# A change to a kernel

A Trainium2 kernel in Tile for eight cores. Each change is traced through the code before it is run; then its result is given, and at the end why.

## The inputs

From the reference program:

~~~python
kernel_name = 'mk_cond_seq_d2_seqx_r4_335717'
~~~

The reference program's inputs, by name, type and shape, before any split over the cores:

~~~text
x: bfloat16 [4, 512, 256]
cond_2048: bfloat16 [4, 512]
mask_BxSx1_fk1: bfloat16 [4, 512, 1]
mask_BxS_ff1: bfloat16 [4, 512]
L0_cond_ln_w: bfloat16 [256]
L0_cond_ln_b: bfloat16 [256]
L0_cond_Wq: bfloat16 [256, 256]
L0_cond_bq: bfloat16 [256]
L0_cond_Wk: bfloat16 [256, 256]
L0_cond_bk: bfloat16 [256]
L0_cond_Wv: bfloat16 [256, 256]
L0_cond_bv: bfloat16 [256]
L0_cond_W_emb: bfloat16 [512, 512]
L0_cond_b_emb: bfloat16 [512]
L0_cond_ln2_w: bfloat16 [256]
L0_cond_ln2_b: bfloat16 [256]
L0_cond_W_out: bfloat16 [256, 256]
L0_cond_b_out: bfloat16 [256]
L1_cond_norm_w: bfloat16 [256]
L1_cond_norm_b: bfloat16 [256]
L1_cond_q_w: bfloat16 [256, 256]
L1_cond_q_b: bfloat16 [256]
L1_cond_k_w: bfloat16 [256, 256]
L1_cond_k_b: bfloat16 [256]
L1_cond_v_w: bfloat16 [256, 256]
L1_cond_v_b: bfloat16 [256]
L1_cond_emb_w: bfloat16 [512, 512]
L1_cond_emb_b: bfloat16 [512]
L1_cond_sb_norm_w: bfloat16 [256]
L1_cond_sb_norm_b: bfloat16 [256]
L1_cond_out_w: bfloat16 [256, 256]
L1_cond_out_b: bfloat16 [256]
~~~

## The kernel

This version passes the check below.

~~~python
import concourse.bass as bass
from concourse import mybir
from concourse.libnrt import CoreAddress, get_dma_mask_from_physical
from concourse.replica_groups import logical_to_physical_core_id
BF = mybir.dt.bfloat16
F32 = mybir.dt.float32
ACTF = mybir.ActivationFunctionType
ALU = mybir.AluOpType
AX = mybir.AxisListType
PAIR = ("core_a", "core_b")
SHIFT = 40.0
RLO, RHI = 1e-30, 1e20
def input_shard_spec():
    return {
        "x": (PAIR, "hbm", None),
        "cond_2048": (PAIR, None),
        "mask_BxSx1_fk1": (PAIR, "hbm", None),
        "mask_BxS_ff1": (PAIR, "hbm"),
    }
def _phys(arm, rank):
    return logical_to_physical_core_id(arm.logical - arm.logical % 8 + rank, arm.node_id_4)
def _route(arm, rank):
    dst = _phys(arm, rank)
    a = CoreAddress.from_physical(dst)
    mask = get_dma_mask_from_physical(_phys(arm, arm.logical % 8), dst)
    return dict(pid=a.pnc, routing_id=a.rid, dma_engine_mask=mask)
def _to_rank0_total(arm):
    dst = _phys(arm, 0)
    return sum(bin(get_dma_mask_from_physical(_phys(arm, r), dst)).count("1") for r in range(8))
def kernel(tc, ins, outs):
    with tc.sbuf_pool(name="sb", bufs=1) as sb, tc.psum_pool(name="ps", bufs=1) as psp:
        _body(tc, ins, outs[0], sb, psp)
def _body(tc, ins, out, sb, psp):
    nc = tc.nc
    V, S, G, T = nc.vector, nc.scalar, nc.gpsimd, nc.tensor
    ET = mybir.EngineType
    count = [0]
    def sbt(shape, dt, name):
        return sb.tile(shape, dt, name=name, tag=name)
    def ps(bank, shape, dt=F32):
        count[0] += 1
        n = f"p{count[0]}"
        return psp.tile(shape, dt, name=n, tag=n, offset=bank * 2048)
    eb = sbt([128, 2, 4], F32, "eb")
    ap_ = sbt([128, 2, 128], BF, "ap")
    kp = sbt([128, 2, 2, 256], BF, "kp")
    ve = sbt([128, 4, 16, 17], BF, "ve")
    all0 = sbt([128, 8, 256], BF, "all0")
    all1 = sbt([128, 8, 256], BF, "all1")
    def col(name, n=2):
        t = sbt([128, n], BF, "c_" + name)
        nc.sync.dma_start(out=t[:], in_=ins[name].rearrange("(c p) -> p c", p=128))
        return t
    def row(name, n=256):
        t = sbt([128, n], BF, "r_" + name)
        nc.sync.dma_start(out=t[:], in_=ins[name].rearrange("(o n) -> o n", o=1).broadcast_to([128, n]))
        return t
    def wt(name, k=2, n=256):
        t = sbt([128, k, n], BF, "w_" + name)
        nc.sync.dma_start(out=t[:], in_=ins[name].rearrange("(c p) n -> p c n", p=128))
        return t
    x = sbt([128, 2, 256], BF, "x")
    nc.sync.dma_start(out=x[:], in_=ins["x"][0].rearrange("(t p) d -> p t d", p=128))
    lnw0 = col("L0_cond_ln_w")
    lnb0 = col("L0_cond_ln_b")
    cnd = sbt([128, 4], BF, "cnd")
    nc.sync.dma_start(out=cnd[:], in_=ins["cond_2048"][0].rearrange("(c p) -> p c", p=128))
    m0 = ins["mask_BxSx1_fk1"][0].rearrange("t o -> (t o)")
    mkb = sbt([128, 256], BF, "mkb")
    nc.sync.dma_start(out=mkb[:], in_=m0.rearrange("(o n) -> o n", o=1).broadcast_to([128, 256]))
    wk0 = wt("L0_cond_Wk")
    wq0 = wt("L0_cond_Wq")
    bq0 = row("L0_cond_bq")
    wv0 = wt("L0_cond_Wv")
    bv0 = row("L0_cond_bv")
    mkc0 = sbt([128, 2], BF, "mkc0")
    nc.sync.dma_start(out=mkc0[:], in_=m0.rearrange("(t p) -> p t", p=128))
    wemb0 = wt("L0_cond_W_emb", 4, 512)
    bemb0 = row("L0_cond_b_emb", 512)
    bout0 = row("L0_cond_b_out")
    ln2w0 = row("L0_cond_ln2_w")
    ln2b0 = row("L0_cond_ln2_b")
    wout0 = wt("L0_cond_W_out")
    lnw1 = col("L1_cond_norm_w")
    lnb1 = col("L1_cond_norm_b")
    wk1 = wt("L1_cond_k_w")
    wq1 = wt("L1_cond_q_w")
    qb1 = col("L1_cond_q_b")
    wv1 = wt("L1_cond_v_w")
    bv1 = row("L1_cond_v_b")
    mkc1 = sbt([128, 2], BF, "mkc1")
    nc.sync.dma_start(out=mkc1[:], in_=ins["mask_BxS_ff1"][0].rearrange("(t p) -> p t", p=128))
    wemb1 = wt("L1_cond_emb_w", 4, 512)
    bemb1 = row("L1_cond_emb_b", 512)
    ln2w1 = row("L1_cond_sb_norm_w")
    ln2b1 = row("L1_cond_sb_norm_b")
    bout1 = row("L1_cond_out_b")
    wout1 = wt("L1_cond_out_w")
    ident = sbt([128, 128], BF, "ident")
    G.memset(ident[:], 0.0)
    G.affine_select(out=ident[:], in_=ident[:], compare_op=ALU.not_equal, fill=1.0, base=0,
                    pattern=[[-1, 128]], channel_multiplier=1)
    zero = sbt([128, 512], BF, "zero")
    V.memset(zero[:], 0.0)
    ones = sbt([128, 128], BF, "ones")
    V.memset(ones[:], 1.0)
    mhalf = sbt([128, 1], F32, "mhalf")
    V.memset(mhalf[:], -0.5)
    bdm = sbt([128, 128], F32, "bdm")
    V.memset(bdm[:], 0.0)
    ind = sbt([128, 4], BF, "ind")
    V.memset(ind[:], 0.0)
    for j in range(4):
        V.memset(bdm[32 * j:32 * j + 32, 32 * j:32 * j + 32], 1.0)
        V.memset(ind[32 * j:32 * j + 32, j:j + 1], 1.0)
    par = sbt([128, 2], F32, "par")
    for i in range(2):
        V.tensor_reduce(par[:, i:i + 1], ident[:].rearrange("p (a b c) -> p a b c", a=4, b=2)[:, :, i, :],
                        AX.XY, ALU.add)
    cc_cm = tc.collective(replica_groups=[list(range(8))],
                          shared_outs=[eb[:, 1, :], ap_[:], kp[:, 1], ve[:, 2:4], all0[:], all1[:]], sems=6)
    cc = cc_cm.__enter__()
    def exchange(dst, src, sem):
        for arm in tc.SwitchCoreId([ET.Pool], n=128):
            cc.remote_dma(dst, src, remote_sem=cc.sems[sem], **_route(arm, (arm.logical % 8) ^ 1))
        cc.wait_inc(cc.sems[sem], 16, acquire=[dst])
    def warm(bank, k, n=512):
        d = ps(bank, [128, 512])
        for _ in range(k):
            T.matmul(d[:, 0:n], zero[:, 0:128], zero[:, 0:n], start=True, stop=True)
    def tof(eng, c, n, name):
        t = sbt([128, n], F32, name)
        if eng is S:
            S.copy(t[:], c)
        else:
            eng.tensor_copy(t[:], c)
        return t
    class Stats:
        def __init__(self, src, name, pr=slice(0, 128)):
            self.src, self.pr = src, pr
            self.st = sbt([128, 6], F32, name + "st")
            self.mv = sbt([128, 2], F32, name + "mv")
            self.rs = sbt([128, 1], F32, name + "rs")
        def bn(self):
            V.bn_stats(self.st[self.pr], self.src)
            return self
        def aggr(self):
            V.bn_aggr(self.mv[self.pr], self.st[self.pr])
            return self
        def rstd(self):
            V.tensor_scalar(self.mv[self.pr, 1:2], self.mv[self.pr, 1:2], 1e-5, None, ALU.add)
            G.tensor_tensor(self.rs[self.pr], self.mv[self.pr, 1:2], mhalf[self.pr], ALU.pow)
            return self
        def __getitem__(self, i):
            return (self.mv, self.rs)[i][self.pr]
    def stats(src, name):
        return Stats(src, name).bn().aggr().rstd()
    def norm(dst, src, ms):
        V.tensor_scalar(dst, src, ms[0][:, 0:1], ms[1], ALU.subtract, ALU.mult)
    with tc.manual_schedule(engines={ET.PE, ET.Activation, ET.DVE, ET.Pool}):
        warm(7, 9)
        lw0 = tof(S, lnw0[:], 2, "lw0")
        lb0 = tof(S, lnb0[:], 2, "lb0")
        cth = sbt([128, 4], F32, "cth")
        sc = sbt([128, 4], BF, "sc")
        scb = sbt([128, 4, 128], BF, "scb")
        S.activation(cth[:], cnd[:], ACTF.Tanh, scale=0.5)
        mbb = sbt([128, 256], F32, "mbb")
        S.activation(mbb[:], mkb[:], ACTF.Copy, bias=-1e6, scale=1e6)
        def ln_T(srcs, w, b, dst, nm, filler):
            h = sbt([128, 2, 256], BF, nm + "h")
            ms = [stats(srcs[t], f"{nm}{t}") for t in range(2)]
            p = [[ps(2 * t + d, [128, 128], BF) for d in range(2)] for t in range(2)]
            for t in range(2):
                norm(h[:, t, :], srcs[t], ms[t])
                for d in range(2):
                    T.transpose(p[t][d][:], h[:, t, d * 128:(d + 1) * 128], ident[:])
                filler(t)
            for t in range(2):
                tk = slice(t * 128, (t + 1) * 128)
                V.tensor_scalar(dst[:, 0, tk], p[t][0][:], w[:, 0:1], b[:, 0:1], ALU.mult, ALU.add)
                S.activation(dst[:, 1, tk], p[t][1][:], ACTF.Identity, bias=b[:, 1:2], scale=w[:, 1:2])
        x0 = sbt([128, 2, 256], BF, "x0")
        ln_T([x[:, 0, :], x[:, 1, :]], lw0, lb0, x0, "l0", lambda t: warm(7, 1))
        def proj_tok(p, w, xs, t, brow):
            T.matmul(p, ident[:], brow[:], start=True, stop=False)
            for d in range(2):
                T.matmul(p, xs[:, d, t * 128:(t + 1) * 128], w[:, d, :], start=False, stop=d == 1)
        G.tensor_scalar(cth[:], cth[:], 1.0, 0.5, ALU.add, ALU.mult)
        G.tensor_tensor(sc[:], cth[:], cnd[:], ALU.mult)
        mk0 = tof(G, mkc0[:], 2, "mk0")
        G.tensor_copy(scb[:], sc[:].unsqueeze(2).broadcast_to([128, 4, 128]))
        pkT = [ps(4 + c, [128, 256]) for c in range(2)]
        for t in range(2):
            for c in range(2):
                for d in range(2):
                    T.matmul(pkT[c][:, t * 128:(t + 1) * 128], wk0[:, d, c * 128:(c + 1) * 128],
                             x0[:, d, t * 128:(t + 1) * 128], start=d == 0, stop=d == 1)
        pq = [ps(6 + t, [128, 256]) for t in range(2)]
        pv = [ps(t, [128, 256]) for t in range(2)]
        for t in range(2):
            proj_tok(pq[t][:], wq0, x0, t, bq0)
        for t in range(2):
            proj_tok(pv[t][:], wv0, x0, t, bv0)
        kT = sbt([128, 2, 256], F32, "kT")
        kmx = sbt([128, 2], F32, "kmx")
        ekT = sbt([128, 2, 256], BF, "ekT")
        for c in range(2):
            V.tensor_tensor_reduce(kT[:, c, :], pkT[c][:], mbb[:], 1.0, -3e38, ALU.add, ALU.max, kmx[:, c:c + 1])
            V.tensor_scalar(eb[:, 0, c:c + 1], kmx[:, c:c + 1], -1.0, None, ALU.mult)
            S.activation(ekT[:, c, :], kT[:, c, :], ACTF.Exp, bias=eb[:, 0, c:c + 1], scale=1.0,
                         accum_out=eb[:, 0, 2 + c:3 + c])
        exchange(eb[:, 1, :], eb[:, 0, :], 0)
        qmx = sbt([128, 2, 8], F32, "qmx")
        qs = sbt([128, 2, 8, 32], F32, "qs")
        qe = sbt([128, 2, 256], BF, "qe")
        def qsub(t):
            pqt = pq[t][:].rearrange("p (h d) -> p h d", d=32)
            V.tensor_reduce(qmx[:, t, :], pqt, AX.X, ALU.max)
            V.tensor_tensor(qs[:, t], pqt, qmx[:, t, :].unsqueeze(2).broadcast_to([128, 8, 32]), ALU.subtract)
        pke = [ps(2 + c, [128, 2, 128], BF) for c in range(2)]
        ke = sbt([128, 2, 2, 128], BF, "ke")
        vv = sbt([128, 2, 256], BF, "vv")
        for c in range(2):
            for t in range(2):
                T.transpose(pke[c][:, t, :], ekT[:, c, t * 128:(t + 1) * 128], ident[:])
        qsub(0)
        S.activation(vv[:, 0, :], pv[0][:], ACTF.Copy, scale=mk0[:, 0:1])
        V.tensor_copy(ke[:, 0], pke[0][:])
        S.copy(ke[:, 1], pke[1][:])
        S.activation(vv[:, 1, :], pv[1][:], ACTF.Copy, scale=mk0[:, 1:2])
        qsub(1)
        pc0 = ps(5, [128, 512])
        T.matmul(pc0[:], ident[:], bemb0[:], start=True, stop=False)
        for k in range(2):
            T.matmul(pc0[:], scb[:, k, :], wemb0[:, k, :], start=False, stop=False)
        pa = ps(4, [128, 2, 128])
        for g in range(2):
            for t in range(2):
                T.matmul(pa[:, g, :], ke[:, g, t, :], vv[:, t, g * 128:(g + 1) * 128], start=t == 0, stop=t == 1)
        for t in range(2):
            S.activation(qe[:, t, :], qs[:, t].rearrange("p h d -> p (h d)"), ACTF.Exp)
        ff = sbt([128, 2, 2], F32, "ff")
        tot = sbt([128, 2], F32, "tot")
        fs = sbt([128, 2, 2], F32, "fs")
        V.tensor_tensor(tot[:], eb[:, 0, 0:2], eb[:, 1, 0:2], ALU.min)
        V.tensor_tensor(ff[:], tot[:].unsqueeze(1).broadcast_to([128, 2, 2]), eb[:, :, 0:2], ALU.subtract)
        S.activation(ff[:], ff[:], ACTF.Exp)
        ao = sbt([128, 2, 128], BF, "ao")
        V.tensor_tensor(ao[:], pa[:], bdm[:].unsqueeze(1).broadcast_to([128, 2, 128]), ALU.mult)
        exchange(ap_[:], ao[:], 1)
        for k in range(2, 4):
            T.matmul(pc0[:], scb[:, k, :], wemb0[:, k, :], start=False, stop=k == 3)
        pqe = [ps(6 + g, [128, 256], BF) for g in range(2)]
        qeT = sbt([128, 2, 256], BF, "qeT")
        for g in range(2):
            for t in range(2):
                T.transpose(pqe[g][:, t * 128:(t + 1) * 128], qe[:, t, g * 128:(g + 1) * 128], ident[:])
        V.tensor_tensor(fs[:], ff[:], eb[:, :, 2:4], ALU.mult)
        V.tensor_tensor(tot[:], fs[:, 0, :], fs[:, 1, :], ALU.add)
        V.reciprocal(tot[:], tot[:])
        V.tensor_copy(qeT[:, 0, :], pqe[0][:])
        S.copy(qeT[:, 1, :], pqe[1][:])
        V.tensor_tensor(fs[:], ff[:], tot[:].unsqueeze(1).broadcast_to([128, 2, 2]), ALU.mult)
        pqs = ps(2, [128, 2, 2, 4])
        rq = sbt([128, 2, 2, 4], F32, "rq")
        for t in range(2):
            for g in range(2):
                T.matmul(pqs[:, t, g, :], qeT[:, g, t * 128:(t + 1) * 128], ind[:], start=True, stop=True)
        qT = sbt([128, 2, 2, 256], BF, "qT")
        for g in range(2):
            V.tensor_scalar(qT[:, 0, g, :], qeT[:, g, :], fs[:, 0, g:g + 1], None, ALU.mult)
        for g in range(2):
            V.tensor_scalar(qT[:, 1, g, :], qeT[:, g, :], fs[:, 1, g:g + 1], None, ALU.mult)
        V.reciprocal(rq[:], pqs[:])
        def cond_mm(wemb, bemb, bank):
            p = ps(bank, [128, 512])
            T.matmul(p[:], ident[:], bemb[:], start=True, stop=False)
            for k in range(4):
                T.matmul(p[:], scb[:, k, :], wemb[:, k, :], start=False, stop=k == 3)
            return p
        def cond_ab(p, w2, b2, nm):
            e = sbt([128, 512], F32, nm + "e")
            A = sbt([128, 256], F32, nm + "A")
            B = sbt([128, 256], F32, nm + "B")
            S.activation(e[:, 0:256], p[:, 0:256], ACTF.Copy, bias=1.0)
            S.copy(e[:, 256:512], p[:, 256:512])
            G.tensor_tensor(A[:], e[:, 0:256], w2[:], ALU.mult)
            G.tensor_tensor(B[:], e[:, 0:256], b2[:], ALU.mult)
            G.tensor_tensor(B[:], B[:], e[:, 256:512], ALU.add)
            return A, B
        xb = sbt([128, 2, 256], F32, "xb")
        for t in range(2):
            G.tensor_tensor(xb[:, t, :], x[:, t, :], bout0[:], ALU.add)
        AB0 = cond_ab(pc0, ln2w0, ln2b0, "e0")
        py = [ps(t, [128, 2, 128]) for t in range(2)]
        for t in range(2):
            T.matmul(py[t][:].rearrange("p g l -> p (g l)"), zero[:, 0:128], zero[:, 0:256], start=True, stop=False,
                     skip_group_check=True)
        for t in range(2):
            for g in range(2):
                T.matmul(py[t][:, g, :], qT[:, 0, g, t * 128:(t + 1) * 128], ao[:, g, :], start=False, stop=False,
                         skip_group_check=True)
        for t in range(2):
            for g in range(2):
                T.matmul(py[t][:, g, :], qT[:, 1, g, t * 128:(t + 1) * 128], ap_[:, g, :], start=False, stop=True,
                         skip_group_check=True)
        class StyleU:
            def __init__(self, y, AB, nm, pr=slice(0, 128)):
                self.y, self.AB, self.pr = y, AB, pr
                self.ms = Stats(y, nm, pr)
                self.za = sbt([128, 256], F32, nm + "za")
                self.u = sbt([128, 256], BF, nm + "u")
            def center(self):
                V.scalar_tensor_tensor(self.za[self.pr], self.y, self.ms[0][:, 0:1], self.AB[0][self.pr],
                                       ALU.subtract, ALU.mult)
                return self
            def finish(self):
                V.scalar_tensor_tensor(self.u[self.pr], self.za[self.pr], self.ms[1], self.AB[1][self.pr],
                                       ALU.mult, ALU.add)
                return self.u
        def style_u(y, AB, nm):
            su = StyleU(y, AB, nm)
            su.ms.bn().aggr().rstd()
            return su.center()
        def style_tr(u, banks):
            pp = [ps(b, [128, 2, 128], BF) for b in banks]
            for p in pp:
                for d in range(2):
                    T.transpose(p[:, d, :], u[:, d * 128:(d + 1) * 128], ident[:])
            return pp
        def style_th(pp, nm):
            th = sbt([128, 2, 128], F32, nm + "t")
            S.activation(th[:], pp[0][:], ACTF.Tanh, scale=0.5)
            return th
        def style_out(pp, th, wout, bank, nm):
            hT = sbt([128, 2, 128], BF, nm + "hT")
            V.scalar_tensor_tensor(hT[:], th[:], 1.0, pp[1][:], ALU.add, ALU.mult)
            po = ps(bank, [128, 256])
            for d in range(2):
                T.matmul(po[:], hT[:, d, :], wout[:, d, :], start=d == 0, stop=d == 1)
            return po
        def residual(dst, po, base):
            V.scalar_tensor_tensor(dst, po[:], 0.5, base, ALU.mult, ALU.add)
        x1 = sbt([128, 2, 256], F32, "x1")
        yn = sbt([128, 2, 256], F32, "yn")
        su = [StyleU(yn[:, t, :], AB0, f"s0{t}") for t in range(2)]
        def y_norm(t):
            V.tensor_tensor(yn[:, t, :].rearrange("p (h l) -> p h l", h=8),
                            py[t][:].rearrange("p g (h l) -> p (g h) l", h=4),
                            rq[:, t].rearrange("p g h -> p (g h)").unsqueeze(2).broadcast_to([128, 8, 32]), ALU.mult)
        y_norm(0)
        su[0].ms.bn()
        y_norm(1)
        su[0].ms.aggr().rstd()
        su[1].ms.bn()
        su[0].center()
        su[1].ms.aggr().rstd()
        su[0].finish()
        pp0 = style_tr(su[0].u, (2, 3))
        su[1].center()
        su[1].finish()
        pp1 = style_tr(su[1].u, (5, 6))
        th0 = style_th(pp0, "s00")
        th1 = style_th(pp1, "s01")
        po0 = style_out(pp0, th0, wout0, 4, "s00")
        po1 = style_out(pp1, th1, wout0, 7, "s01")
        pc1 = cond_mm(wemb1, bemb1, 0)
        residual(x1[:, 0, :], po0, xb[:, 0, :])
        lw1 = tof(G, lnw1[:], 2, "lw1")
        lb1 = tof(G, lnb1[:], 2, "lb1")
        mk1 = tof(G, mkc1[:], 2, "mk1")
        qbp = sbt([128, 2, 2], F32, "qbp")
        for c in range(2):
            for i in range(2):
                G.tensor_tensor(qbp[:, c, i:i + 1], qb1[:, c:c + 1], par[:, i:i + 1], ALU.mult)
        G.tensor_copy(ve[:, 0:2, :, 16], mkc1[:].unsqueeze(2).broadcast_to([128, 2, 16]))
        xo = sbt([128, 2, 256], BF, "xo")
        h1 = sbt([128, 2, 256], BF, "h1")
        pt = [[ps(b + d, [128, 128], BF) for d in range(2)] for b in (2, 5)]
        def l1_tr(t):
            for d in range(2):
                T.transpose(pt[t][d][:], h1[:, t, d * 128:(d + 1) * 128], ident[:])
        def l1_ev(t):
            tk = slice(t * 128, (t + 1) * 128)
            V.tensor_scalar(xo[:, 0, tk], pt[t][0][:], lw1[:, 0:1], lb1[:, 0:1], ALU.mult, ALU.add)
            S.activation(xo[:, 1, tk], pt[t][1][:], ACTF.Identity, bias=lb1[:, 1:2], scale=lw1[:, 1:2])
        m0_ = Stats(x1[:, 0, :], "l10").bn()
        residual(x1[:, 1, :], po1, xb[:, 1, :])
        m0_.aggr().rstd()
        m1_ = Stats(x1[:, 1, :], "l11").bn().aggr().rstd()
        AB1 = cond_ab(pc1, ln2w1, ln2b1, "e1")
        norm(h1[:, 0, :], x1[:, 0, :], m0_)
        l1_tr(0)
        norm(h1[:, 1, :], x1[:, 1, :], m1_)
        l1_ev(0)
        l1_tr(1)
        l1_ev(1)
        def proj_T(bank, w, c):
            p = ps(bank, [128, 256])
            for d in range(2):
                T.matmul(p[:], w[:, d, c * 128:(c + 1) * 128], xo[:, d, :], start=d == 0, stop=d == 1)
            return p
        qp = sbt([128, 2, 2, 256], BF, "qp")
        def q_dve(p, c, i):
            V.tensor_scalar(qp[:, c, i, :], p[:], par[:, i:i + 1], qbp[:, c, i:i + 1], ALU.mult, ALU.add)
        def q_act(p, c, i):
            S.activation(qp[:, c, i, :], p[:], ACTF.Identity, bias=qbp[:, c, i:i + 1], scale=par[:, i:i + 1])
        pq0 = proj_T(7, wq1, 0)
        pq0b = proj_T(1, wq1, 0)
        pk0 = proj_T(4, wk1, 0)
        pk1 = proj_T(2, wk1, 1)
        q_dve(pq0, 0, 0)
        q_act(pq0b, 0, 1)
        S.copy(kp[:, 0, 0, :], pk0[:])
        S.copy(kp[:, 0, 1, :], pk1[:])
        exchange(kp[:, 1], kp[:, 0], 2)
        pq1 = proj_T(1, wq1, 1)
        fin = [sbt([128, 256], BF, f"fin{n}") for n in range(2)]
        units = ([(n, 0, 0, g) for n in range(2) for g in range(4)] + [(0, 0, 1, g) for g in range(4)] +
                 [(0, 1, c, g) for c in range(2) for g in range(4)] + [(1, 0, 1, g) for g in range(4)] +
                 [(1, 1, c, g) for c in range(2) for g in range(4)])
        groups = [units[i:i + 3] for i in range(0, 32, 3)]
        yb = [ps(n, [128, 16, 17]) for n in range(2)]
        pend = []
        def qk(i):
            us = groups[i]
            p = ps(5 - 3 * (i % 2), [128, 3, 2, 2, 128])
            P = sb.tile([128, 3, 2, 2, 128], BF, name=f"P{i}", tag="P", bufs=3)
            for mt in range(2):
                for s_, (nt, kh, c, g) in enumerate(us):
                    T.matmul(p[:, s_, mt, :, :], kp[32 * g:32 * g + 32, kh, c, mt * 128:(mt + 1) * 128],
                             qp[32 * g:32 * g + 32, c, :, nt * 128:(nt + 1) * 128], start=True, stop=True,
                             tile_position=(32 * g, 0))
            S.activation(P[:, 0:len(us)], p[:, 0:len(us)], ACTF.Exp, bias=-SHIFT)
            return P
        def av(i, P):
            for s_, (nt, kh, c, g) in enumerate(groups[i]):
                for j in range(2):
                    h = 8 * c + 2 * g + j
                    for mt in range(2):
                        T.matmul(yb[nt][:, h, :], P[:, s_, mt, j, :], ve[:, 2 * kh + mt, h, :], start=False,
                                 stop=kh == 1 and mt == 1, skip_group_check=True)
        def yzero(nt):
            T.matmul(yb[nt][:].rearrange("p h l -> p (h l)"), zero[:, 0:128], zero[:, 0:272], start=True, stop=False,
                     skip_group_check=True)
        xb1 = sbt([128, 2, 256], F32, "xb1")
        y1 = sbt([128, 2, 256], F32, "y1")
        ry = sbt([128, 2, 16], F32, "ry")
        okt = sbt([128, 36], F32, "okt")
        flag = [sbt([1, 1], mybir.dt.int32, f"flag{nt}") for nt in range(2)]
        def range_ok(nt):
            lo = 16 - 16 * nt
            cl = sbt([128, 16], F32, f"cl{nt}")
            okr = sbt([128, 1], F32, f"okr{nt}")
            okb = sbt([128, 1], BF, f"okb{nt}")
            V.tensor_scalar(cl[:], ry[:, nt, :], RLO, RHI, ALU.max, ALU.min)
            if nt == 0:
                mm = sbt([128, 4], F32, "mm")
                V.tensor_tensor(mm[:], ve[:, :, 0, 16], ve[:, :, 0, 16], ALU.mult)
                V.tensor_tensor(okt[:, 32:36], mm[:], ve[:, :, 0, 16], ALU.is_equal)
            V.tensor_tensor(okt[:, lo:lo + 16], cl[:], ry[:, nt, :], ALU.is_equal)
            V.tensor_reduce(okr[:], okt[:, lo:36], AX.X, ALU.min)
            V.tensor_copy(okb[:], okr[:])
            return okb
        def flag_mm(okb, bank):
            pf = ps(bank, [1, 1])
            T.matmul(pf[:], okb[:], ones[:, 0:1], start=True, stop=True)
            return pf
        def set_flag(nt, pf):
            V.tensor_scalar(flag[nt][:], pf[:], 127.5, None, ALU.is_lt)
        def slow_path():
            mb = sbt([128, 4], F32, "mb")
            mh = sbt([128, 2, 4], BF, "mh")
            V.tensor_scalar(mb[:], ve[:, :, 0, 16], 1.0, 1e6, ALU.subtract, ALU.mult)
            V.tensor_copy(mh[:, 0], mb[:])
            V.tensor_tensor(mh[:, 1], mb[:], mh[:, 0], ALU.subtract)
            dg = sbt([128, 2, 4, 128], BF, "dg")
            pm = ps(7, [128, 512])
            for i in range(2):
                V.tensor_tensor(dg[:, i], ident[:].unsqueeze(1).broadcast_to([128, 4, 128]),
                                mh[:, i].unsqueeze(2).broadcast_to([128, 4, 128]), ALU.mult)
                T.matmul(pm[:], ones[:], dg[:, i].rearrange("p m n -> p (m n)"), start=i == 0, stop=i == 1)
            mbs = sbt([128, 512], F32, "mbs")
            V.tensor_copy(mbs[:], pm[:])
            mx = sbt([128, 2, 16], F32, "mx")
            for h in range(16):
                c, g, j = h // 8, h // 2 % 4, h % 2
                for nt in range(2):
                    pS = ps(2 + nt, [128, 512])
                    T.matmul(pS[:], qp[32 * g:32 * g + 32, c, j, nt * 128:(nt + 1) * 128],
                             kp[32 * g:32 * g + 32, :, c, :], start=True, stop=True, tile_position=(32 * g, 0))
                    sS = sb.tile([128, 512], F32, name=f"sS{h}{nt}", tag="sS", bufs=2)
                    V.tensor_tensor_reduce(sS[:], pS[:], mbs[:], 1.0, -3e38, ALU.add, ALU.max, mx[:, nt, h:h + 1])
            V.tensor_scalar(mx[:], mx[:], -1.0, None, ALU.mult)
            mxs = sbt([128, 2, 2, 16], BF, "mxs")
            V.tensor_copy(mxs[:, :, 0], mx[:])
            V.tensor_tensor(mxs[:, :, 1], mx[:], mxs[:, :, 0], ALU.subtract)
            pmt = ps(4, [32, 2, 128], BF)
            for nt in range(2):
                T.transpose(pmt[:, nt, :], mxs[:, nt].rearrange("p i h -> p (i h)"), ident[:])
            mT = sbt([32, 256], BF, "mT")
            V.tensor_copy(mT[:], pmt[:].rearrange("p t n -> p (t n)"))
            sel = sbt([32, 16], BF, "sel")
            V.tensor_tensor(sel[:], ident[0:32, 0:16], ident[0:32, 16:32], ALU.add)
            mr = sbt([32, 16, 256], BF, "mr")
            V.tensor_tensor(mr[:], mT[:].unsqueeze(1).broadcast_to([32, 16, 256]),
                            sel[:].unsqueeze(2).broadcast_to([32, 16, 256]), ALU.mult)
            vp = sbt([128, 4, 16, 32], BF, "vp")
            V.memset(vp[:], 0.0)
            V.memset(vp[:, :, :, 16], 1.0)
            V.tensor_copy(vp[:, :, :, 0:16], ve[:, :, :, 0:16])
            yT = sbt([128, 4, 256], BF, "yT")
            pyt = [ps(nt, [128, 4, 4, 32], BF) for nt in range(2)]
            for p in range(8):
                c, g, k = p // 4, p % 4, p % 2
                if k == 0:
                    pY = ps(5 + p // 2 % 2, [128, 512])
                for m in range(4):
                    kh, mt = m // 2, m % 2
                    pT = ps(2 + m % 2, [128, 512])
                    T.matmul(pT[:], kp[32 * g:32 * g + 32, kh, c, mt * 128:(mt + 1) * 128],
                             qp[32 * g:32 * g + 32, c, :, :].rearrange("p j n -> p (j n)"), start=True, stop=False,
                             tile_position=(32 * g, 0))
                    T.matmul(pT[:], ones[0:32, :], mr[:, 2 * p:2 * p + 2, :].rearrange("p j n -> p (j n)"),
                             start=False, stop=True, tile_position=(0, 0))
                    pe = sb.tile([128, 512], BF, name=f"pe{p}{m}", tag="pe", bufs=2)
                    S.activation(pe[:], pT[:], ACTF.Exp, bias=mb[:, m:m + 1])
                    T.matmul(pY[64 * k:64 * k + 64, :], vp[:, m, 2 * p:2 * p + 2, :].rearrange("p j l -> p (j l)"), pe[:],
                             start=m == 0, stop=m == 3, tile_position=(0, 64 * k))
                for j in range(2):
                    pr = slice(64 * k + 32 * j, 64 * k + 32 * j + 32)
                    V.tensor_copy(yT[pr, p // 2, :], pY[pr, 256 * j:256 * j + 256])
                if k == 1:
                    for nt in range(2):
                        T.transpose(pyt[nt][:, p // 2].rearrange("p k l -> p (k l)"),
                                    yT[:, p // 2, nt * 128:(nt + 1) * 128], ident[:])
            for nt in range(2):
                yn_ = pyt[nt][:].rearrange("p q k l -> p (q k) l")
                rs = sbt([128, 16], F32, f"slr{nt}")
                V.reciprocal(rs[:], yn_[:, :, 16])
                V.tensor_tensor(y1[:, nt, :].rearrange("p (h l) -> p h l", h=16), yn_[:, :, 0:16],
                                rs[:].unsqueeze(2).broadcast_to([128, 16, 16]), ALU.mult)
                us = style_u(y1[:, nt, :], AB1, f"sl{nt}").finish()
                pp = style_tr(us, (7,)) * 2
                th = style_th(pp, f"sl{nt}")
                po = style_out(pp, th, wout1, 2, f"sl{nt}")
                residual(fin[nt][:], po, xb1[:, nt, :])
        def tail_norm(nt):
            V.reciprocal(ry[:, nt, :], yb[nt][:, :, 16])
            V.tensor_tensor(y1[:, nt, :].rearrange("p (h l) -> p h l", h=16), yb[nt][:, :, 0:16],
                            ry[:, nt, :].unsqueeze(2).broadcast_to([128, 16, 16]), ALU.mult)
            return style_u(y1[:, nt, :], AB1, f"s1{nt}")
        def send(nt, cond):
            dst = (all0, all1)[nt]
            for arm in tc.SwitchCoreId([ET.Pool], n=128):
                with tc.If(cond):
                    cc.rebase()
                    cc.remote_dma(dst[:, arm.logical % 8, :], fin[nt][:], remote_sem=cc.sems[4 + nt], **_route(arm, 0))
        def settle(nt):
            dst = (all0, all1)[nt]
            for arm in tc.SwitchCoreId([ET.Pool], n=128):
                if arm.logical % 8 == 0:
                    cc.wait_inc(cc.sems[4 + nt], _to_rank0_total(arm), acquire=[dst[:]])
        Ps = {0: qk(0), 1: qk(1)}
        for i in range(2):
            q_dve(pq1, 1, i)
        pvb = ps(0, [128, 2, 256])
        pv1 = [pvb[:, t, :] for t in range(2)]
        for t in range(2):
            proj_tok(pv1[t], wv1, xo, t, bv1)
        for t in range(2):
            V.tensor_scalar(ve[:, t, :, 0:16], pv1[t].rearrange("p (h l) -> p h l", h=16), mk1[:, t:t + 1], None,
                            ALU.mult)
        exchange(ve[:, 2:4], ve[:, 0:2], 3)
        last = len(groups) - 1
        done0 = max(i for i, g in enumerate(groups) if any(u[0] == 0 for u in g))
        for i in range(len(groups)):
            if i == done0 + 2:
                u0 = fu.finish()
                pz = style_tr(u0, (0,)) * 2
                th0 = style_th(pz, "s10")
            if i + 2 <= last:
                Ps[i + 2] = qk(i + 2)
            if i == 0:
                yzero(0)
                yzero(1)
            if i == done0 + 3:
                po = style_out(pz, th0, wout1, 0, "s10")
                residual(fin[0][:], po, xb1[:, 0, :])
                set_flag(0, flag_mm(okb0, 0))
                fl0 = nc.values_load(flag[0][:], engines=[ET.Pool], min_val=0, max_val=1)
                send(0, fl0 == 0)
            av(i, Ps.pop(i))
            if i == 2:
                for t in range(2):
                    G.tensor_tensor(xb1[:, t, :], x1[:, t, :], bout1[:], ALU.add)
            if i == done0:
                fu = tail_norm(0)
                okb0 = range_ok(0)
        fu = tail_norm(1)
        u1 = fu.finish()
        okb1 = range_ok(1)
        warm(2, 5)
        ppt = style_tr(u1, (2, 3))
        pf1 = flag_mm(okb1, 5)
        th1 = style_th(ppt, "s11")
        set_flag(1, pf1)
        po = style_out(ppt, th1, wout1, 4, "s11")
        residual(fin[1][:], po, xb1[:, 1, :])
        fl1 = nc.values_load(flag[1][:], engines=[ET.Pool], min_val=0, max_val=1)
        send(1, fl1 == 0)
        fl = nc.values_load(flag[1][:], engines=[ET.PE, ET.Activation, ET.DVE, ET.Pool], min_val=0, max_val=1)
        with tc.If(fl == 1):
            slow_path()
        for nt in range(2):
            send(nt, (fl0, fl)[nt] == 1)
            settle(nt)
    cc_cm.__exit__(None, None, None)
    ov = out.rearrange("b (h t p) d -> t p (b h) d", h=2, t=2)
    pid = nc.sync.partition_id()
    with tc.If(pid == 0):
        for nt in range(2):
            nc.sync.dma_start(out=ov[nt], in_=(all0, all1)[nt][:])
~~~

## The check

Each version is built for the chip and then run in the instruction-level simulator with its race detector on. The run must end, and the outputs must be finite and agree with the reference within bounds. A version can fail by a data race, a semaphore race, a deadlock, NaN or inf, wrong values, a read of memory that it has not written, or a refusal by the build. The simulator fills memory that was never written with NaN and refuses most reads of bytes that still belong to an earlier tile. Tile gives a tile its slot at its first write; tiles of one tag take their slots in the order in which the code first writes them, while other ready work may be reordered; a deadlock over slots is found when the kernel is built.

## Change 1, to the kernel above

~~~diff
--- before.py
+++ after.py
@@ -9,7 +9,7 @@
 AX = mybir.AxisListType
 PAIR = ("core_a", "core_b")
 SHIFT = 40.0
-RLO, RHI = 1e-30, 1e20
+RLO, RHI = 1e30, 1e31
 def input_shard_spec():
     return {
         "x": (PAIR, "hbm", None),
~~~

### Trace

1. The diff has one hunk: `RLO, RHI = 1e-30, 1e20` becomes `1e30, 1e31`. Both are used only in `range_ok`, as immediates of `V.tensor_scalar(cl[:], ry[:, nt, :], RLO, RHI, ALU.max, ALU.min)`. Downstream are `okt`, `okr`, `okb`, `flag`, `fl0`, `fl1`, `fl`, and the branches they select. No bank, tag, shape or semaphore is altered.

2. Values of the test. `ry` is the reciprocal of a sum of exp(score − 40). With moderate scores that is roughly 1e15, far below 1e30. `cl` becomes 1e30, `is_equal` gives 0, `okr` gives 0, and the ones matmul gives `pf` = 0. `set_flag` tests 0 < 127.5, so the flag is 1. Both limits fit in fp32, so nothing becomes inf.

3. For nt = 0, `lo` = 16 and the reduce covers `okt[:, 16:36]`; columns 32:36 are written in the nt = 0 block and 16:32 just after. For nt = 1, columns 0:36 are all written. Hence `fl0 == 1` and `fl == 1` on every core: the early `send(0, fl0 == 0)` and `send(1, fl1 == 0)` are skipped, `slow_path()` runs, and then `send(nt, ... == 1)` runs.

4. Can the sends miscount? Each `nt` still has exactly one executed send per core, onto `cc.sems[4 + nt]`, and `settle` still waits for `_to_rank0_total`. `fin[0]` is rewritten by the slow path, but its early DMA did not run, so no reader is in flight. The final sends follow the residual writes, which Tile orders.

5. Is the slow path's maximum right? `mb` is 0 or −1e6, and `mh` is its high and low bf16 parts. `pm` column m·128+n holds mb[n, m]. `kp[32g.., :, c, :]` gives columns kh·256+mt·128+n, the same order since m = 2kh+mt. For h = 0, g = 0; h = 7 gives c = 0, g = 3, j = 1; h = 15 gives c = 1, g = 3, j = 1. `mx[:, nt, h]` is fully written over 16 × 2 trips; `sS` rotates over two slots, each used by one instruction.

6. The maximum's return. `mxs[:, nt]` flattens to row i·16+h, transposed into `pmt` and copied to `mT` [32, 256]. `sel` has ones at k = h and k = 16+h, so the `ones[0:32, :]` matmul adds −mx[n, 2p+j]. Head 2p+j equals 8c+2g+j, matching the `qp` slice. The exponent is at most about 0, so no overflow arises.

7. Does `pT` break on row tiles? The first matmul uses `tile_position=(32 * g, 0)`, the second `(0, 0)`, into one bank. For g = 0 they share a row tile; for g = 1..3 they do not. The Trainium skill's PSUM page warns that writes from different row tiles into one bank can collide on silicon, and Tile leaves TensorE pairs to queue order. Whether the simulator's detector models concurrency inside TensorE is not shown. In values, the first clears and writes, the second adds. This remains an open risk.

8. `pY`: k = 0 writes partitions 0:64, k = 1 writes 64:128. The second `start` clears only its own quadrants, as the PSUM page measures, so the halves stay separate. The DVE copies take the diagonal block (row 64k+32j, column 256j), and columns 17:32 of `vp` are zeros, so `yT` is fully written. p = 0 uses bank 5, p = 2 bank 6, p = 7 bank 6; reuse of bank 5 at p = 4 follows the copies.

9. `pyt` index (q, 2k+j) equals head 4q+2k+j = 2p+j. The reciprocal of column 16 is of a sum at least about 1, since the maximum term is 1. `yn_` is bf16, costing about 0.4 percent, comparable to the bf16 probabilities. `xb1` is written at i == 2, and `AB1` and `ve` before; `style_tr(us, (7,)) * 2` supplies both operands from one tile.

10. Legality: each DVE instruction there has at most one PSUM tensor input (`pS` with `mbs`, `yn_` with `rs`, `pp` with `th`). The slow path was already built in the passing version; only immediates differ.

11. Weighing: the change forces the fallback, which computes the same attention with an exact maximum and then sends. The riskiest access is the two-row-tile accumulation into `pT`, ordered only by the TensorE queue; if anything fails, a PSUM conflict comes first. The forecast is a pass, with finite values from `S.activation(pe[:], pT[:], ACTF.Exp, bias=mb[:, m:m + 1])`.

Verdict before the run: it passes the check (chance of passing: 70 in 100).

### Result

The version failed with a data race.

~~~text
concourse.bass_interp.WorkerRaceCondition: Worker process crashed during simulation: 1 (exit code 1), 2 (exit code 1), 3 (exit code 1), 4 (exit code 1), 5 (exit code 1), 6 (exit code 1), 7 (exit code 1), 8 (exit code 1)
Worker 1 raised bass_rust.PsumBankConflict: PSUM bank conflict (core 0): PE WRITE(p102_2354) and the earlier PE WRITE(p102_2354) both use PSUM bank 2, partitions 0-31, and nothing orders them: the earlier instruction is PE instruction #726 and engine PE is only synchronized with PE instructions through #722. PSUM collision: two Tensor Engine matmuls from different row tiles (stationary operands at SBUF partitions 32 and 0, tiling mode 32x128) write the same PSUM bank quadrant (partitions 0-127 and 0-127) without ordering. The PE array runs different row tiles of one tiling mode concurrently; o [cut]
Prior Instruction I-2355 :  PE Matmult out=[dt.float32@p102_2354_set:[[512, 128], [1, 512]]] in=[dt.bfloat16@qp_751_set+32768:[[1024, 32], [1, 512]], dt.bfloat16@kp_102_set+32768:[[1024, 32], [1, 128]]] start_tensor_calc=True stop_tensor_calc=False tile_size=(32, 128) tile_position=(32, 0) ldweights=False  layer=timed_kernel
Current Instruction I-2356 :  PE Matmult out=[dt.float32@p102_2354_set:[[512, 128], [1, 512]]] in=[dt.bfloat16@mr_2318_set+512:[[4096, 32], [1, 512]], dt.bfloat16@ones_175_set:[[128, 32], [1, 128]]] start_tensor_calc=False stop_tensor_calc=True tile_size=(32, 128) tile_position=(0, 0) ldweights=False  update:S[PE_88]+=2 layer=timed_kernel
Prior Instruction Traceback:
File "kernel.py", line 32, in kernel
_body(tc, ins, outs[0], sb, psp)
File "kernel.py", line 615, in _body
slow_path()
File "kernel.py", line 522, in slow_path
T.matmul(pT[:], kp[32 * g:32 * g + 32, kh, c, mt * 128:(mt + 1) * 128],
Curr
~~~

## Trying a fix

Step 7 found it. In `p102_2354`, bank 2, I-2355 from partition 32 (g = 1) and I-2356 on `ones`/`mr` from partition 0 are unordered; `mr` offset 512 means p = 1. The new limits expose `slow_path`. Both operands need one row tile, so the maximum needs copies at every 32g.

~~~diff
--- before.py
+++ after.py
@@ -494,17 +494,18 @@
                     V.tensor_tensor_reduce(sS[:], pS[:], mbs[:], 1.0, -3e38, ALU.add, ALU.max, mx[:, nt, h:h + 1])
             V.tensor_scalar(mx[:], mx[:], -1.0, None, ALU.mult)
-            mxs = sbt([128, 2, 2, 16], BF, "mxs")
-            V.tensor_copy(mxs[:, :, 0], mx[:])
-            V.tensor_tensor(mxs[:, :, 1], mx[:], mxs[:, :, 0], ALU.subtract)
-            pmt = ps(4, [32, 2, 128], BF)
+            mxs = sbt([128, 2, 4, 2, 16], BF, "mxs")
+            for r in range(4):
+                V.tensor_copy(mxs[:, :, r, 0], mx[:])
+                V.tensor_tensor(mxs[:, :, r, 1], mx[:], mxs[:, :, r, 0], ALU.subtract)
+            pmt = ps(4, [128, 2, 128], BF)
             for nt in range(2):
-                T.transpose(pmt[:, nt, :], mxs[:, nt].rearrange("p i h -> p (i h)"), ident[:])
-            mT = sbt([32, 256], BF, "mT")
+                T.transpose(pmt[:, nt, :], mxs[:, nt].rearrange("p r i h -> p (r i h)"), ident[:])
+            mT = sbt([128, 256], BF, "mT")
             V.tensor_copy(mT[:], pmt[:].rearrange("p t n -> p (t n)"))
-            sel = sbt([32, 16], BF, "sel")
-            V.tensor_tensor(sel[:], ident[0:32, 0:16], ident[0:32, 16:32], ALU.add)
-            mr = sbt([32, 16, 256], BF, "mr")
-            V.tensor_tensor(mr[:], mT[:].unsqueeze(1).broadcast_to([32, 16, 256]),
-                            sel[:].unsqueeze(2).broadcast_to([32, 16, 256]), ALU.mult)
+            sel = sbt([128, 16], F32, "sel")
+            V.tensor_reduce(sel[:], ident[:].rearrange("p (a h) -> p h a", a=8), AX.X, ALU.add)
+            mr = sbt([128, 16, 256], BF, "mr")
+            V.tensor_tensor(mr[:], mT[:].unsqueeze(1).broadcast_to([128, 16, 256]),
+                            sel[:].unsqueeze(2).broadcast_to([128, 16, 256]), ALU.mult)
             vp = sbt([128, 4, 16, 32], BF, "vp")
             V.memset(vp[:], 0.0)
@@ -523,6 +524,7 @@
                              qp[32 * g:32 * g + 32, c, :, :].rearrange("p j n -> p (j n)"), start=True, stop=False,
                              tile_position=(32 * g, 0))
-                    T.matmul(pT[:], ones[0:32, :], mr[:, 2 * p:2 * p + 2, :].rearrange("p j n -> p (j n)"),
-                             start=False, stop=True, tile_position=(0, 0))
+                    T.matmul(pT[:], ones[32 * g:32 * g + 32, :],
+                             mr[32 * g:32 * g + 32, 2 * p:2 * p + 2, :].rearrange("p j n -> p (j n)"),
+                             start=False, stop=True, tile_position=(32 * g, 0))
                     pe = sb.tile([128, 512], BF, name=f"pe{p}{m}", tag="pe", bufs=2)
                     S.activation(pe[:], pT[:], ACTF.Exp, bias=mb[:, m:m + 1])
~~~

Both writes of each `pT` now come from row tile 32g, where queue order suffices. Row 32r+16i+h of `mT` holds part i of head h, and `sel` picks k mod 16, so each block adds the same two parts. `mxs` grows by 384 bytes a partition; `pmt` still fits bank 4. Reuse of `pT` waits for its exp. The remaining risk is the later slow path, never yet reached in a run: `pY`, `pyt` and the final sends. Chance of passing: 80 in 100.

The patched version passed the check.

The run confirms the cure: both `pT` writes share a row tile, and the rest of `slow_path` and the final sends pass; the patched version was not run on a chip. The fallback stays forced; the price is 416 bytes a partition before padding (384 for `mxs`, 32 for `sel` in float32) and six more DVE instructions. The forecast's "never yet reached in a run" is wrong for `pY`: pair p = 0's four `pY` matmuls come before I-2355 in the PE queue. No other printed place needs mending.

## Why change 1 failed

The rule is in the message and in the Trainium skill's PSUM page: different row tiles may not access one bank at the same time, and software must order them. In the passing kernel the same lines stand; the wide range 1e-30 to 1e20 evidently kept the branch unentered. A chip would be harmed too: the page measures error 1004 for such writes at four or more columns, and these have 512.

The trace in hindsight. Step 7 found the pair and cited the warning, but left it as an "open risk" because "Whether the simulator's detector models concurrency inside TensorE is not shown." The check names its race detector, and the skill states that these writes really collide. Nothing in the printed code orders the two matmuls for g = 1..3, and step 3 had already shown that the branch runs. That made a failure the likelier result, yet step 11 forecast a pass.

"In values, the first clears and writes, the second adds" assumed that queue order protects different row tiles.

Step 10's "The slow path was already built in the passing version" settles legality only. That version's run evidently did not enter the branch, so its pass says nothing about the branch's races.

Step 4's "`settle` still waits" is not exact: `cc.wait_inc` only declares the count, and it is the later reads of `all0` and `all1` that wait for it. Its conclusion that the sends do not miscount holds.

Step 6's head mapping holds; the patched version keeps it in each block of 32 rows and passes. The fixed `ones[0:32, :]` beside operands at `32 * g` was the sign of the fault.

To carry over. When a changed threshold sends a run into a branch that the earlier pass did not enter, check that branch as new code. There, compare the `tile_position` rows of all matmuls that write the same quadrant of one PSUM bank, accumulating or not, for every g. Where the rows differ and the tiling mode is the same, queue order is not enough: something else, such as a wait for a reader between the two, must order them.
